# A change to a kernel

A Trainium2 kernel in Tile for eight cores. Each change is traced through the code before it is run; then its result is given, and at the end why.

## The inputs

From the reference program:

~~~python
kernel_name = 'mk_decoder_postln_d1_seqx_r4_7a6b06'
~~~

The reference program's inputs, by name, type and shape, before any split over the cores:

~~~text
x: bfloat16 [16, 256, 512]
ctx_2048: bfloat16 [16, 256, 512]
L0_attn_Wq: bfloat16 [512, 512]
L0_attn_Wk: bfloat16 [512, 512]
L0_attn_Wv: bfloat16 [512, 512]
L0_attn_Wo: bfloat16 [512, 512]
L0_attn_lambda_q1: bfloat16 [16]
L0_attn_lambda_k1: bfloat16 [16]
L0_attn_lambda_q2: bfloat16 [16]
L0_attn_lambda_k2: bfloat16 [16]
L0_attn_subln_weight: bfloat16 [32]
L0_xattn_Wq: bfloat16 [256, 256]
L0_xattn_bq: bfloat16 [256]
L0_xattn_Wk: bfloat16 [256, 256]
L0_xattn_bk: bfloat16 [256]
L0_xattn_Wv: bfloat16 [256, 256]
L0_xattn_bv: bfloat16 [256]
L0_xattn_Wo: bfloat16 [256, 256]
L0_xattn_bo: bfloat16 [256]
L0_ffn_W_up: bfloat16 [2048, 512]
L0_ffn_W_gate: bfloat16 [2048, 512]
L0_ffn_W_down: bfloat16 [512, 2048]
~~~

## The kernel

This version passes the check below.

~~~python
import math
import concourse.bass as bass
from concourse import mybir
from concourse.masks import make_identity
AF = mybir.ActivationFunctionType
ALU = mybir.AluOpType
AX = mybir.AxisListType
F32 = mybir.dt.float32
BF = mybir.dt.bfloat16
I32 = mybir.dt.int32
C8 = ("core_a", "core_b", "hbm")
GROUPS = [list(range(8))]
LAMBDA_INIT = 0.8 - 0.6 * math.exp(-0.3 * 12)
def input_shard_spec():
    return {
        "x": (C8, None, None),
        "ctx_2048": (C8, None, None),
        "L0_ffn_W_up": (C8, None),
        "L0_ffn_W_gate": (C8, None),
        "L0_ffn_W_down": (None, C8),
    }
class Kernel:
    def __init__(self, tc, ins, outs, const, work, pt_pool, sc, pv, mm):
        self.tc, self.nc, self.ins, self.outs = tc, tc.nc, ins, outs
        self.const, self.work, self.pt_pool = const, work, pt_pool
        self.sc, self.pv, self.mm = sc, pv, mm
    def load_t(self, name, ap, rows, cols):
        t = self.const.tile([128, cols // 128, rows], BF, name=name)
        self.nc.sync.dma_start_transpose(out=t[:], in_=ap)
        return t
    def setup(self):
        nc, c, ins = self.nc, self.const, self.ins
        self.xT = [None, None]
        self.wu = c.tile([128, 512], BF, name="wu")
        nc.vector.memset(self.wu[:], 0.0)
        lam = c.tile([16, 4], BF, name="lam")
        for i, n in enumerate(("q1", "k1", "q2", "k2")):
            nc.scalar.dma_start(out=lam[:, i:i + 1], in_=ins["L0_attn_lambda_" + n].rearrange("(p o) -> p o", o=1))
        self.xT[0] = self.load_t("xT0", ins["x"][0], 256, 512)
        self.wqT = c.tile([128, 4, 512], BF, name="wqT")
        self.wkT = c.tile([128, 4, 512], BF, name="wkT")
        for lo, hi in ((0, 128), (128, 512)):
            nc.sync.dma_start_transpose(out=self.wqT[:, :, lo:hi], in_=ins["L0_attn_Wq"][lo:hi, :])
            nc.sync.dma_start_transpose(out=self.wkT[:, :, lo:hi], in_=ins["L0_attn_Wk"][lo:hi, :])
            if lo == 0:
                self.wvT = self.load_t("wvT", ins["L0_attn_Wv"][:, :], 512, 512)
        self.xT[1] = self.load_t("xT1", ins["x"][1], 256, 512)
        self.bqk = c.tile([128, 2, 2], BF, name="bqk")
        for i, n in enumerate(("bq", "bk")):
            nc.gpsimd.dma_start(out=self.bqk[:, i, :], in_=ins["L0_xattn_" + n].rearrange("(j p) -> p j", p=128))
        self.bvb = c.tile([128, 256], BF, name="bvb")
        nc.gpsimd.dma_start(out=self.bvb[:], in_=ins["L0_xattn_bv"].rearrange("(o f) -> o f", o=1).partition_broadcast(128))
        subw = c.tile([128, 1], BF, name="subw")
        for q in range(4):
            nc.gpsimd.dma_start(out=subw[32 * q:32 * q + 32, :], in_=ins["L0_attn_subln_weight"].rearrange("(p o) -> p o", o=1))
        self.bo = c.tile([128, 256], BF, name="bo")
        nc.gpsimd.memset(self.bo[:], 0.0)
        nc.gpsimd.dma_start(out=self.bo[0:1, :], in_=ins["L0_xattn_bo"].rearrange("(o f) -> o f", o=1))
        self.ones0 = c.tile([128, 512], BF, name="ones0")
        nc.gpsimd.memset(self.ones0[:], 0.0)
        nc.gpsimd.memset(self.ones0[0:1, :], 1.0)
        self.xn, self.cx = [], []
        for b in range(2):
            self.xn.append(c.tile([128, 2, 512], BF, name=f"xn{b}"))
            self.cx.append(c.tile([128, 2, 512], BF, name=f"cx{b}"))
        self.mask = c.tile([128, 2], F32, name="mask")
        nc.vector.memset(self.mask[:, 0:1], 0.0)
        nc.vector.memset(self.mask[:, 1:2], 1.0)
        for q in range(4):
            nc.vector.memset(self.mask[32 * q:32 * q + 16, 0:1], 1.0)
            nc.vector.memset(self.mask[32 * q:32 * q + 16, 1:2], 0.0)
        self.ident = c.tile([128, 128], BF, name="ident")
        make_identity(nc, self.ident[:])
        self.ones = c.tile([128, 128], F32, name="ones")
        nc.gpsimd.memset(self.ones[:], 1.0)
        self.mhalf = c.tile([128, 2], F32, name="mhalf")
        nc.gpsimd.memset(self.mhalf[:], -0.5)
        self.vA = [c.tile([128, 2, 16, 33], BF, name=f"vA{b}") for b in range(2)]
        self.vX = [c.tile([128, 4, 16, 17], BF, name=f"vX{b}") for b in range(2)]
        for b in range(2):
            nc.gpsimd.memset(self.vA[b][:, :, :, 32:33], 1.0)
            nc.gpsimd.memset(self.vX[b][:, :, :, 16:17], 1.0)
        lp = c.tile([16, 2], F32, name="lp")
        lv = lam[:].rearrange("p (a b) -> p a b", b=2)
        nc.vector.tensor_tensor(lp[:], lv[:, :, 0], lv[:, :, 1], ALU.mult)
        ps = self.mm.tile([128, 512], F32, name="mm")
        nc.tensor.matmul(ps[:, 0:2], self.ones[0:16, :], lp[:], start=True, stop=True)
        self.warm(self.sc.tile([128, 2, 512], F32, name="sc")[:, 0, :], 14)
        le = c.tile([128, 2], F32, name="le")
        nc.scalar.activation(le[:], ps[:, 0:2], AF.Exp)
        self.neglam = c.tile([128, 1], F32, name="neglam")
        nc.vector.scalar_tensor_tensor(self.neglam[:], le[:, 1:2], -LAMBDA_INIT, le[:, 0:1], ALU.add, ALU.subtract)
        self.subw = c.tile([128, 1], F32, name="subwf")
        nc.vector.tensor_scalar(self.subw[:], subw[:], 1.0 - LAMBDA_INIT, None, ALU.mult)
        self.bqkf = c.tile([128, 2, 2], F32, name="bqkf")
        nc.vector.tensor_copy(self.bqkf[:], self.bqk[:])
    def setup_late(self):
        ins = self.ins
        nc, c = self.nc, self.const
        self.woT = self.load_t("woT", ins["L0_attn_Wo"][:, :], 512, 512)
        self.xwqT = self.load_t("xwqT", ins["L0_xattn_Wq"][:, :], 256, 256)
        self.xwkT = self.load_t("xwkT", ins["L0_xattn_Wk"][:, :], 256, 256)
        self.xwvT = self.load_t("xwvT", ins["L0_xattn_Wv"][:, :], 256, 256)
        self.xwoT = self.load_t("xwoT", ins["L0_xattn_Wo"][:, :], 256, 256)
        for t, n, b in ((self.xn, "x", 0), (self.cx, "ctx_2048", 0), (self.xn, "x", 1), (self.cx, "ctx_2048", 1)):
            nc.sync.dma_start(out=t[b][:], in_=ins[n][b].rearrange("(a p) e -> p a e", p=128))
        self.raw = c.tile([128, 3, 1024], BF, name="raw")
        for i, (n, rows, cols) in enumerate((("up", 256, 512), ("gate", 256, 512), ("down", 512, 256))):
            nc.sync.dma_start_transpose(
                out=self.raw[:, i, :].rearrange("p (k r) -> p k r", r=rows), in_=ins["L0_ffn_W_" + n][:, :])
    def ffn_weights(self):
        tc, nc, c = self.tc, self.nc, self.const
        junk = c.tile([128, 1024], BF, name="junk")
        part = c.tile([128, 3], F32, name="part")
        for i in range(3):
            nc.vector.scalar_tensor_tensor(junk[:], self.raw[:, i, :], -1.0, self.raw[:, i, :], ALU.mult, ALU.max, accum_out=part[:, i:i + 1])
            yield 0, 2
        ps = self.mm.tile([128, 512], F32, name="mm")
        nc.tensor.matmul(ps[:, 0:3], self.ones[:], part[:], start=True, stop=True)
        mine = c.tile([128, 8], F32, name="mine")
        nc.vector.memset(mine[:], 0.0)
        nc.vector.tensor_copy(mine[:, 0:3], ps[:, 0:3])
        every = c.tile([128, 8, 8], F32, name="every")
        with tc.collective(replica_groups=GROUPS, shared_outs=[every[:]], sems=1) as cc:
            n = cc.remote_dma_broadcast_einops(every[:], mine[:], remote_sem=cc.sems[0], repeat="R p f -> S p R f")
            cc.wait_inc(cc.sems[0], n, acquire=[every[:]])
        tot = c.tile([128, 8], F32, name="tot")
        nc.vector.tensor_reduce(tot[:], every[:].rearrange("p r f -> p f r"), AX.X, ALU.add)
        s = c.tile([128, 3], F32, name="s")
        nc.vector.tensor_scalar(s[:], tot[:, 0:3], 1.0 / (2048 * 512), 1e-8, ALU.mult, ALU.add)
        thr = c.tile([128, 2, 3], F32, name="thr")
        nc.vector.tensor_scalar(thr[:, 0, :], s[:], 0.5, None, ALU.mult)
        nc.vector.tensor_scalar(thr[:, 1, :], s[:], -0.5, None, ALU.mult)
        self.hsu = thr[:, 0, 0:1]
        cs = c.tile([128, 1], F32, name="cs")
        nc.vector.tensor_tensor(cs[:], thr[:, 0, 0:1], s[:, 1:2], ALU.mult)
        self.cs = c.tile([128, 1], F32, name="cs2")
        nc.vector.tensor_tensor(self.cs[:], cs[:], s[:, 2:3], ALU.mult)
        yield 100, 4
        q = self.raw
        for i in range(3):
            nc.vector.tensor_scalar(junk[:], q[:, i, :], thr[:, 0, i:i + 1], None, ALU.is_gt)
            nc.vector.tensor_scalar(q[:, i, :], q[:, i, :], thr[:, 1, i:i + 1], None, ALU.is_lt)
            nc.vector.tensor_tensor(q[:, i, :], junk[:], q[:, i, :], ALU.subtract)
            yield 0, 2
        self.wg = c.tile([128, 8, 3, 1024], BF, name="wg")
        with tc.collective(replica_groups=GROUPS, shared_outs=[self.wg[:]], sems=1) as cc:
            n = cc.remote_dma_broadcast_einops(self.wg[:], q[:], remote_sem=cc.sems[0], repeat="R p a f -> S p R a f")
            cc.wait_inc(cc.sems[0], n, acquire=[self.wg[:]])
        yield 0, 0
    def rsqrt(self, v, n):
        nc, w = self.nc, self.work
        y = w.tile([128, n], F32, name=f"rs_y{n}")
        t = w.tile([128, n], F32, name=f"rs_t{n}")
        if n <= 2:
            nc.gpsimd.tensor_tensor(y[:], v, self.mhalf[:, 0:n], ALU.pow)
            return y
        nc.vector.tensor_scalar(t[:].bitcast(I32), v.bitcast(I32), 1, None, ALU.logical_shift_right)
        nc.vector.tensor_scalar(y[:].bitcast(I32), t[:].bitcast(I32), -1.0, float(0x5F3759DF), ALU.mult, ALU.add)
        for _ in range(3):
            nc.vector.tensor_tensor(t[:], y[:], y[:], ALU.mult)
            nc.vector.scalar_tensor_tensor(t[:], t[:], -0.5, v, ALU.mult, ALU.mult)
            nc.vector.scalar_tensor_tensor(y[:], t[:], 1.5, y[:], ALU.add, ALU.mult)
        return y
    def layernorm(self, ps, out):
        nc, w = self.nc, self.work
        st = w.tile([128, 6], F32, name="ln_st")
        mv = w.tile([128, 2], F32, name="ln_mv")
        ve = w.tile([128, 1], F32, name="ln_ve")
        nc.vector.bn_stats(st[:], ps)
        nc.vector.bn_aggr(mv[:], st[:])
        nc.vector.tensor_scalar(ve[:], mv[:, 1:2], 1e-5, None, ALU.add)
        r = self.rsqrt(ve[:], 1)
        yield
        nc.vector.tensor_scalar(out, ps, mv[:, 0:1], r[:, 0:1], ALU.subtract, ALU.mult)
    def a_proj_qk(self, b, j):
        nc, c = self.nc, self.const
        xT = self.xT[b]
        for which, wT in (("q", self.wqT), ("k", self.wkT)):
            ps = self.mm.tile([128, 512], F32, name="mm")
            for k in range(4):
                nc.tensor.matmul(ps[:, 0:256], wT[:, k, j * 128:j * 128 + 128], xT[:, k, :], start=k == 0, stop=k == 3)
            if which == "q":
                t = c.tile([128, 2, 256], BF, name=f"qA{b}{j}")
                for s in range(2):
                    nc.vector.tensor_scalar(t[:, s, :], ps[:, 0:256], self.mask[:, s:s + 1], None, ALU.mult)
                self.qA[b, j] = t
            else:
                t = c.tile([128, 256], BF, name=f"kA{b}{j}")
                nc.vector.tensor_copy(t[:], ps[:, 0:256])
                self.kA[b, j] = t
            yield 440, 0
    def a_proj_v(self, b):
        nc = self.nc
        for st in range(2):
            ps = self.mm.tile([128, 512], F32, name="mm")
            for k in range(4):
                nc.tensor.matmul(ps[:], self.xT[b][:, k, st * 128:st * 128 + 128], self.wvT[:, k, :], start=k == 0, stop=k == 3)
            nc.vector.tensor_copy(self.vA[b][:, st, :, 0:32], ps[:].rearrange("p (h e) -> p h e", e=32))
            yield 860, 0
    def warm(self, ps, n):
        for _ in range(n):
            self.nc.tensor.matmul(ps, self.wu[:, 0:128], self.wu[:], start=True, stop=True)
    def a_steps(self, b):
        nc, w = self.nc, self.work
        at = self.const.tile([128, 2, 16, 32], BF, name=f"at{b}")
        ms = self.const.tile([128, 2, 16], F32, name=f"ms{b}")
        self.at[b], self.ms[b] = at, ms
        def pv_work(j, qp, pT):
            o = self.pv.tile([128, 2, 2, 2, 33], F32, name="pv")
            for tt in range(2):
                for hh in range(2):
                    h = 4 * j + 2 * qp + hh
                    for s in range(2):
                        for st in range(2):
                            nc.tensor.matmul(o[:, tt, hh, s, :], pT[:, st, hh, s, tt * 128:tt * 128 + 128],
                                             self.vA[b][:, st, h, :], start=st == 0, stop=st == 1)
                if tt == 0:
                    yield
            h0 = 4 * j + 2 * qp
            r = w.tile([128, 2, 2, 2], F32, name="a_r")
            nc.vector.reciprocal(r[:], o[:, :, :, :, 32])
            a2 = w.tile([128, 2, 2, 32], F32, name="a_2")
            a1 = w.tile([128, 2, 2, 32], F32, name="a_1")
            rr = [r[:, :, :, s:s + 1].broadcast_to([128, 2, 2, 32]) for s in range(2)]
            nc.vector.scalar_tensor_tensor(a2[:], o[:, :, :, 1, 0:32], self.neglam[:, 0:1], rr[1], ALU.mult, ALU.mult)
            nc.vector.tensor_tensor(a1[:], o[:, :, :, 0, 0:32], rr[0], ALU.mult)
            nc.vector.tensor_tensor(at[:, :, h0:h0 + 2, :], a1[:], a2[:], ALU.add)
            sq = w.tile([128, 2, 2, 32], F32, name="a_sq")
            nc.gpsimd.tensor_tensor(sq[:], at[:, :, h0:h0 + 2, :], at[:, :, h0:h0 + 2, :], ALU.mult)
            yield
            nc.vector.tensor_reduce(ms[:, :, h0:h0 + 2], sq[:], AX.X, ALU.add)
            self.a_done[b] += 1
        for j in range(4):
            for qp in range(2):
                q, kk = self.qA[b, j], self.kA[b, j]
                pT = self.pt_pool.tile([128, 2, 2, 2, 256], BF, name="pT")
                for st in range(2):
                    sc = self.sc.tile([128, 2, 512], F32, name="sc")
                    self.warm(sc[:, 0, :], self.spare)
                    for hh in range(2):
                        r = 32 * (2 * qp + hh)
                        nc.tensor.matmul(sc[:, hh, :], kk[r:r + 32, st * 128:st * 128 + 128],
                                         q[r:r + 32].rearrange("p s t -> p (s t)"), start=True, stop=True, tile_position=(r, 0))
                    nc.scalar.activation(pT[:, st].rearrange("p h s t -> p (h s t)"), sc[:].rearrange("p h t -> p (h t)"), AF.Exp, scale=0.25)
                    yield
                self.pv_queue.append(pv_work(j, qp, pT))
    def a_post(self, b):
        nc, w = self.nc, self.work
        at, ms = self.at[b], self.ms[b]
        if b == 0:
            nc.gpsimd.tensor_scalar(self.woT[:], self.woT[:], self.subw[:, 0:1], None, ALU.mult)
        aT = self.const.tile([128, 4, 256], BF, name="aT")
        for half in range(2):
            while self.a_done[b] < 4 * half + 4:
                yield 0, 1
            m = w.tile([128, 2, 8], F32, name="a_ms")
            nc.vector.tensor_scalar(m[:], ms[:, :, 8 * half:8 * half + 8], 1.0 / 32, 1e-5, ALU.mult, ALU.add)
            r = self.rsqrt(m[:].rearrange("p a h -> p (a h)"), 16)
            an = w.tile([128, 2, 256], BF, name="an")
            nc.vector.tensor_tensor(an[:].rearrange("p a (h e) -> p a h e", e=32), at[:, :, 8 * half:8 * half + 8, :],
                                    r[:].rearrange("p (a h) -> p a h", a=2).unsqueeze(3).broadcast_to([128, 2, 8, 32]), ALU.mult)
            yield 0, 2
            pt = self.mm.tile([128, 2, 256], BF, name="mm")
            for tt in range(2):
                for k in range(2):
                    nc.tensor.transpose(pt[:, k, tt * 128:tt * 128 + 128], an[:, tt, k * 128:k * 128 + 128], self.ident[:])
            nc.vector.tensor_copy(aT[:, 2 * half:2 * half + 2, :], pt[:])
            yield 280, 1
        x1 = self.const.tile([128, 2, 512], BF, name=f"x1{b}")
        self.x1[b] = x1
        for tt in range(2):
            ps = self.mm.tile([128, 512], F32, name="mm")
            nc.tensor.matmul(ps[:], self.ident[:], self.xn[b][:, tt, :], start=True, stop=False)
            for k in range(4):
                nc.tensor.matmul(ps[:], aT[:, k, tt * 128:tt * 128 + 128], self.woT[:, k, :], start=False, stop=k == 3)
            fin = self.layernorm(ps[:], x1[:, tt, :])
            next(fin)
            yield 1100, 1
            next(fin, None)
        yield 0, 1
        yield from self.x_q(b)
        self.x_ready[b] = True
    def x_kv(self, b):
        nc, c = self.nc, self.const
        cx = self.cx[b]
        for j in range(2):
            ps = self.mm.tile([128, 512], F32, name="mm")
            for k in range(2):
                nc.tensor.matmul(ps[:], self.xwkT[:, k, j * 128:j * 128 + 128], cx[:, k, :], start=k == 0, stop=k == 1)
            t = c.tile([128, 512], BF, name=f"kX{b}{j}")
            nc.vector.tensor_scalar(t[:], ps[:], self.bqkf[:, 1, j:j + 1], None, ALU.add)
            self.kX[b, j] = t
            yield 430, 0
        for st in range(4):
            ps = self.mm.tile([128, 512], F32, name="mm")
            for k in range(2):
                nc.tensor.matmul(ps[:, 0:256], cx[:, k, st * 128:st * 128 + 128], self.xwvT[:, k, :], start=k == 0, stop=k == 1)
            nc.vector.tensor_tensor(self.vX[b][:, st, :, 0:16], ps[:, 0:256].rearrange("p (h e) -> p h e", e=16),
                                    self.bvb[:].rearrange("p (h e) -> p h e", e=16), ALU.add)
            yield 220, 0
    def x_q(self, b):
        nc = self.nc
        for j in range(2):
            ps = self.mm.tile([128, 512], F32, name="mm")
            for k in range(2):
                nc.tensor.matmul(ps[:], self.xwqT[:, k, j * 128:j * 128 + 128], self.x1[b][:, k, :], start=k == 0, stop=k == 1)
            t = self.const.tile([128, 2, 512], BF, name=f"qX{b}{j}")
            for s in range(2):
                nc.vector.tensor_scalar(t[:, s, :], ps[:], self.bqkf[:, 0, j:j + 1], self.mask[:, s:s + 1], ALU.add, ALU.mult)
            self.qX[b, j] = t
            yield 430, 0
    def x_steps(self, b):
        nc, w = self.nc, self.work
        on = self.const.tile([128, 4, 2, 4, 2, 16], BF, name=f"at{b}")
        self.on[b] = on
        state = {}
        def pv_work(j, par, qp, pT):
            if qp == 0:
                state["o"] = self.pv.tile([128, 4, 4, 17], F32, name="pv")
            o = state["o"]
            for hh in range(2):
                qd = 2 * qp + hh
                h = 8 * j + 2 * qd + par
                for tt in range(4):
                    for st in range(4):
                        nc.tensor.matmul(o[:, tt, qd, :], pT[:, st, hh, tt * 128:tt * 128 + 128], self.vX[b][:, st, h, :],
                                         start=st == 0, stop=st == 3)
                    if tt % 2 == 1 and (hh, tt) != (1, 3):
                        yield
            if qp == 1:
                r = w.tile([128, 4, 4], F32, name="x_r")
                nc.vector.reciprocal(r[:], o[:, :, :, 16])
                nc.vector.tensor_tensor(on[:, :, j, :, par, :], o[:, :, :, 0:16], r[:].unsqueeze(3).broadcast_to([128, 4, 4, 16]), ALU.mult)
                self.x_done[b] += 1
            yield
        for j in range(2):
            for par in range(2):
                for qp in range(2):
                    kk, q = self.kX[b, j], self.qX[b, j]
                    pT = self.pt_pool.tile([128, 4, 2, 512], BF, name="pT")
                    for st in range(4):
                        sc = self.sc.tile([128, 2, 512], F32, name="sc")
                        self.warm(sc[:, 0, :], self.spare)
                        for hh in range(2):
                            r = 32 * (2 * qp + hh)
                            nc.tensor.matmul(sc[:, hh, :], kk[r:r + 32, st * 128:st * 128 + 128], q[r:r + 32, par, :],
                                             start=True, stop=True, tile_position=(r, 0))
                        nc.scalar.activation(pT[:, st].rearrange("p h t -> p (h t)"), sc[:].rearrange("p h t -> p (h t)"), AF.Exp, scale=0.25)
                        yield
                    self.pv_queue.append(pv_work(j, par, qp, pT))
    def x_post(self, b):
        nc, w = self.nc, self.work
        on, x1 = self.on[b], self.x1[b]
        oT = w.tile([128, 2, 512], BF, name="tT")
        onf = on[:].rearrange("p t j q a e -> p t (j q a e)")
        for j in range(2):
            while self.x_done[b] < 2 * j + 2:
                yield 0, 1
            pt = self.mm.tile([128, 512], BF, name="mm")
            for tt in range(4):
                nc.tensor.transpose(pt[:, tt * 128:tt * 128 + 128], onf[:, tt, j * 128:j * 128 + 128], self.ident[:])
            nc.vector.tensor_copy(oT[:, j, :], pt[:])
            yield 280, 1
        x2 = self.const.tile([128, 2, 512], BF, name=f"x2{b}")
        self.x2[b] = x2
        x2T = w.tile([128, 4, 256], BF, name="tT")
        for ot in range(2):
            ps = self.mm.tile([128, 512], F32, name="mm")
            nc.tensor.matmul(ps[:], self.bo[:, ot * 128:ot * 128 + 128], self.ones0[:], start=True, stop=False)
            nc.tensor.matmul(ps[:], self.ident[:], x1[:, ot, :], start=False, stop=False)
            for k in range(2):
                nc.tensor.matmul(ps[:], self.xwoT[:, k, ot * 128:ot * 128 + 128], oT[:, k, :], start=False, stop=k == 1)
            fin = self.layernorm(ps[:], x2[:, ot, :])
            next(fin)
            yield 860, 1
            next(fin, None)
        yield 0, 1
        for tt in range(2):
            pt = self.mm.tile([128, 4, 128], BF, name="mm")
            for k in range(4):
                nc.tensor.transpose(pt[:, k, :], x2[:, tt, k * 128:k * 128 + 128], self.ident[:])
            nc.vector.tensor_copy(x2T[:, :, tt * 128:tt * 128 + 128], pt[:])
        self.x2T[b] = x2T
        yield 560, 1
    def ffn(self, b):
        nc, w = self.nc, self.work
        x2, x2T = self.x2[b], self.x2T[b]
        hT = self.const.tile([128, 16, 256], BF, name="hT")
        for R in range(8):
            if self.tail:
                pair = self.sc.tile([128, 2, 512], F32, name="sc")
                pg_t = self.mm.tile([128, 512], F32, name="mm")
                pu, pg = pair[:, 0, :], pg_t[:]
            else:
                pu_t = self.mm.tile([128, 512], F32, name="mm")
                pg_t = self.mm.tile([128, 512], F32, name="mm")
                pu, pg = pu_t[:], pg_t[:]
            for i, p in ((0, pu), (1, pg)):
                wv = self.wg[:, R, i, :].rearrange("p (k r) -> p k r", r=256)
                for half in range(2):
                    for k in range(4):
                        nc.tensor.matmul(p[:, half * 256:half * 256 + 256], wv[:, k, half * 128:half * 128 + 128], x2T[:, k, :],
                                         start=k == 0, stop=k == 3)
                    if half == 0:
                        yield 440, 0
                if i == 0:
                    th = w.tile([128, 512], F32, name="th")
                    nc.scalar.activation(th[:], pu, AF.Tanh, scale=self.hsu)
                    a = w.tile([128, 512], F32, name="silu")
                    nc.vector.scalar_tensor_tensor(a[:], th[:], 1.0, pu, ALU.add, ALU.mult)
                else:
                    nc.vector.scalar_tensor_tensor(hT[:, 2 * R:2 * R + 2, :].rearrange("p a t -> p (a t)"), pg, self.cs[:, 0:1], a[:], ALU.mult, ALU.mult)
                yield 440, 0
        for tt in range(2):
            ps = self.mm.tile([128, 512], F32, name="mm")
            nc.tensor.matmul(ps[:], self.ident[:], x2[:, tt, :], start=True, stop=False)
            for et in range(16):
                wd = self.wg[:, et // 2, 2, :].rearrange("p (a d) -> p a d", a=2)
                nc.tensor.matmul(ps[:], hT[:, et, tt * 128:tt * 128 + 128], wd[:, et % 2, :], start=False, stop=et == 15)
                if et % 2 == 1 and et != 15:
                    yield 430, 0
            y = w.tile([128, 512], BF, name="y")
            fin = self.layernorm(ps[:], y[:])
            next(fin)
            yield 430, 0
            next(fin, None)
            self.send(b, tt, y)
    def run(self):
        self.qA, self.kA, self.at, self.ms, self.x1, self.kX, self.qX, self.on, self.x2, self.x2T = ({} for _ in range(10))
        self.pv_queue = []
        self.a_done, self.x_done, self.x_ready = [0, 0], [0, 0], [False, False]
        self.tail = False
        self.spare = 0
        def drain(g):
            for _ in g:
                pass
        slot = 0
        budget = 0
        bg = []
        def turn(ns):
            nonlocal budget
            budget = min(budget + ns, ns + 400)
            for e in list(bg):
                if callable(e[1]):
                    if e[0] > slot or not e[2]():
                        continue
                    e[1] = e[1]()
                while budget > 0 and e[0] <= slot:
                    r = next(e[1], None)
                    if r is None:
                        bg.remove(e)
                        break
                    budget -= r[0]
                    e[0] = max(e[0], slot + r[1])
                if budget <= 0:
                    break
            self.spare = max(0, min(ns, budget)) // 213
        def pv_chunk():
            while self.pv_queue:
                if next(self.pv_queue[0], "end") == "end":
                    self.pv_queue.pop(0)
                    continue
                break
        yes = lambda: True
        drain(self.a_proj_qk(0, 0))
        bg += [
            [1, lambda: self.a_proj_qk(0, 1), yes],
            [1, lambda: self.a_proj_qk(0, 2), yes],
            [1, lambda: self.a_proj_qk(0, 3), yes],
            [5, lambda: self.a_proj_qk(1, 0), yes],
            [5, lambda: self.a_proj_v(1), yes],
            [9, lambda: self.a_post(0), lambda: self.a_done[0] >= 4],
            [5, lambda: self.a_proj_qk(1, 1), yes],
            [5, lambda: self.x_kv(0), yes],
            [5, lambda: self.a_proj_qk(1, 2), yes],
            [5, lambda: self.a_proj_qk(1, 3), yes],
            [25, lambda: self.a_post(1), lambda: self.a_done[1] >= 4],
            [26, lambda: self.ffn_weights(), yes],
            [34, lambda: self.x_kv(1), yes],
            [40, lambda: self.x_post(0), lambda: self.x_done[0] >= 2],
            [40, lambda: self.ffn(0), lambda: 0 in self.x2T],
            [76, lambda: self.x_post(1), lambda: self.x_done[1] >= 2],
            [76, lambda: self.ffn(1), lambda: 1 in self.x2T],
        ]
        for steps, ready in ((self.a_steps(0), lambda: True), (self.a_steps(1), lambda: (1, 0) in self.kA),
                             (self.x_steps(0), lambda: self.x_ready[0]), (self.x_steps(1), lambda: self.x_ready[1])):
            while not ready():
                pv_chunk()
                turn(800)
                if self.spare:
                    self.warm(self.sc.tile([128, 2, 512], F32, name="sc")[:, 0, :], self.spare)
                slot += 1
            for _ in steps:
                if slot == 1:
                    drain(self.a_proj_v(0))
                pv_chunk()
                turn(450)
                slot += 1
        self.tail = True
        while self.pv_queue or bg:
            if self.pv_queue:
                drain(self.pv_queue.pop(0))
            turn(900)
            slot += 1
    def send(self, b, tt, y):
        tc, nc = self.tc, self.nc
        yg = self.work.tile([128, 8, 512], BF, name="yg")
        with tc.collective(replica_groups=GROUPS, shared_outs=[yg[:]], sems=1) as cc:
            n = cc.remote_dma_broadcast_einops(yg[:], y[:], remote_sem=cc.sems[0], repeat="R p f -> S p R f")
            cc.wait_inc(cc.sems[0], n, acquire=[yg[:]])
        out = self.outs[0].rearrange("(r b) (a p) e -> b a p r e", b=2, p=128)
        nc.sync.dma_start(out=out[b, tt], in_=yg[:])
def kernel(tc, ins, outs):
    nc = tc.nc
    P = bass.MemoryType.PSUM
    with (
        nc.allow_non_contiguous_dma("small parameter vectors"),
        tc.tile_pool(name="const", bufs=1) as const,
        tc.tile_pool(name="work", bufs=2) as work,
        tc.tile_pool(name="pt", bufs=3) as pt_pool,
        tc.tile_pool(name="sc", bufs=2, space=P) as sc,
        tc.tile_pool(name="pv", bufs=2, space=P) as pv,
        tc.tile_pool(name="mm", bufs=2, space=P) as mm,
    ):
        k = Kernel(tc, ins, outs, const, work, pt_pool, sc, pv, mm)
        E = mybir.EngineType
        with tc.manual_schedule(engines={E.PE, E.Activation, E.DVE, E.Pool}):
            k.setup()
            k.setup_late()
            k.run()
~~~

## The check

Each version is built for the chip and then run in the instruction-level simulator with its race detector on. The run must end, and the outputs must be finite and agree with the reference within bounds. A version can fail by a data race, a semaphore race, a deadlock, NaN or inf, wrong values, a read of memory that it has not written, or a refusal by the build. The simulator fills memory that was never written with NaN and refuses most reads of bytes that still belong to an earlier tile. Tile gives a tile its slot at its first write; tiles of one tag take their slots in the order in which the code first writes them, while other ready work may be reordered; a deadlock over slots is found when the kernel is built. The race detector takes semaphore waits and drains, with what follows from them, as order. Queue order serves between TensorE's matmuls and transposes, except in the row-tile case below; on another engine it does not order a compute instruction's write after an earlier compute instruction's read, whatever the distance. It also counts as data races, when nothing orders them, two engines on one PSUM bank and 32-partition quadrant, reads included; two matmuls from different row tiles of one tiling mode into one bank and quadrant; and two Pool instructions in which different Q7 cores both read or both write the same 16 partitions, the cores being counted from each operand's start partition. A wait on an engine's compute instruction covers its earlier compute instructions. Most reads of SBUF or PSUM bytes last written under another tensor's name are refused, padding included.

## Change 1, to the kernel above

~~~diff
--- before.py
+++ after.py
@@ -76,10 +76,14 @@
         self.mhalf = c.tile([128, 2], F32, name="mhalf")
         nc.gpsimd.memset(self.mhalf[:], -0.5)
         self.vA = [c.tile([128, 2, 16, 33], BF, name=f"vA{b}") for b in range(2)]
-        self.vX = [c.tile([128, 4, 16, 17], BF, name=f"vX{b}") for b in range(2)]
+        self.vX = [c.tile([128, 4, 16, 32], BF, name=f"vX{b}") for b in range(2)]
         for b in range(2):
             nc.gpsimd.memset(self.vA[b][:, :, :, 32:33], 1.0)
-            nc.gpsimd.memset(self.vX[b][:, :, :, 16:17], 1.0)
+            nc.gpsimd.memset(self.vX[b][:], 0.0)
+        self.onesX = c.tile([128, 2, 32], BF, name="onesX")
+        nc.vector.memset(self.onesX[:], 0.0)
+        for par in range(2):
+            nc.vector.memset(self.onesX[:, par, 16 * par:16 * par + 16], 1.0)
         lp = c.tile([16, 2], F32, name="lp")
         lv = lam[:].rearrange("p (a b) -> p a b", b=2)
         nc.vector.tensor_tensor(lp[:], lv[:, :, 0], lv[:, :, 1], ALU.mult)
@@ -110,10 +114,10 @@
                 out=self.raw[:, i, :].rearrange("p (k r) -> p k r", r=rows), in_=ins["L0_ffn_W_" + n][:, :])
     def ffn_weights(self):
         tc, nc, c = self.tc, self.nc, self.const
-        junk = c.tile([128, 1024], BF, name="junk")
+        junk = self.work.tile([128, 512], F32, name="th")[:].bitcast(BF)
         part = c.tile([128, 3], F32, name="part")
         for i in range(3):
-            nc.vector.scalar_tensor_tensor(junk[:], self.raw[:, i, :], -1.0, self.raw[:, i, :], ALU.mult, ALU.max, accum_out=part[:, i:i + 1])
+            nc.vector.scalar_tensor_tensor(junk, self.raw[:, i, :], -1.0, self.raw[:, i, :], ALU.mult, ALU.max, accum_out=part[:, i:i + 1])
             yield 0, 2
         ps = self.mm.tile([128, 512], F32, name="mm")
         nc.tensor.matmul(ps[:, 0:3], self.ones[:], part[:], start=True, stop=True)
@@ -139,9 +143,9 @@
         yield 100, 4
         q = self.raw
         for i in range(3):
-            nc.vector.tensor_scalar(junk[:], q[:, i, :], thr[:, 0, i:i + 1], None, ALU.is_gt)
+            nc.vector.tensor_scalar(junk, q[:, i, :], thr[:, 0, i:i + 1], None, ALU.is_gt)
             nc.vector.tensor_scalar(q[:, i, :], q[:, i, :], thr[:, 1, i:i + 1], None, ALU.is_lt)
-            nc.vector.tensor_tensor(q[:, i, :], junk[:], q[:, i, :], ALU.subtract)
+            nc.vector.tensor_tensor(q[:, i, :], junk, q[:, i, :], ALU.subtract)
             yield 0, 2
         self.wg = c.tile([128, 8, 3, 1024], BF, name="wg")
         with tc.collective(replica_groups=GROUPS, shared_outs=[self.wg[:]], sems=1) as cc:
@@ -296,8 +300,10 @@
             ps = self.mm.tile([128, 512], F32, name="mm")
             for k in range(2):
                 nc.tensor.matmul(ps[:, 0:256], cx[:, k, st * 128:st * 128 + 128], self.xwvT[:, k, :], start=k == 0, stop=k == 1)
-            nc.vector.tensor_tensor(self.vX[b][:, st, :, 0:16], ps[:, 0:256].rearrange("p (h e) -> p h e", e=16),
-                                    self.bvb[:].rearrange("p (h e) -> p h e", e=16), ALU.add)
+            hv = lambda ap: ap.rearrange("p (h a e) -> p h a e", a=2, e=16)
+            vv = self.vX[b][:, st].rearrange("p (h a) e -> p h a e", a=2)
+            for par in range(2):
+                nc.vector.tensor_tensor(vv[:, :, par, 16 * par:16 * par + 16], hv(ps[:, 0:256])[:, :, par, :], hv(self.bvb[:])[:, :, par, :], ALU.add)
             yield 220, 0
     def x_q(self, b):
         nc = self.nc
@@ -312,56 +318,51 @@
             yield 430, 0
     def x_steps(self, b):
         nc, w = self.nc, self.work
-        on = self.const.tile([128, 4, 2, 4, 2, 16], BF, name=f"at{b}")
-        self.on[b] = on
+        oT = self.const.tile([128, 2, 512], BF, name="oT")
+        self.oT[b] = oT
         state = {}
-        def pv_work(j, par, qp, pT):
-            if qp == 0:
-                state["o"] = self.pv.tile([128, 4, 4, 17], F32, name="pv")
-            o = state["o"]
-            for hh in range(2):
-                qd = 2 * qp + hh
-                h = 8 * j + 2 * qd + par
-                for tt in range(4):
-                    for st in range(4):
-                        nc.tensor.matmul(o[:, tt, qd, :], pT[:, st, hh, tt * 128:tt * 128 + 128], self.vX[b][:, st, h, :],
-                                         start=st == 0, stop=st == 3)
-                    if tt % 2 == 1 and (hh, tt) != (1, 3):
+        def pv_work(j, par, pTs):
+            if par == 0:
+                state["o"] = self.pv.tile([128, 512], F32, name="pv")
+                state["s"] = self.pv.tile([128, 512], F32, name="pv")
+                for k in "os":
+                    nc.tensor.matmul(state[k][:], self.wu[:, 0:128], self.wu[:], start=True, stop=False)
+            for st in range(4):
+                for k in "os":
+                    for qd in range(4):
+                        h = 8 * j + 2 * qd + par
+                        lhsT = self.vX[b][:, st, h, :] if k == "o" else self.onesX[:, par, :]
+                        nc.tensor.matmul(state[k][32 * qd:32 * qd + 32, :], lhsT, pTs[qd // 2][:, st, qd % 2, :],
+                                         start=False, stop=par == 1 and st == 3, tile_position=(0, 32 * qd))
+                    if (st, k) != (3, "s"):
                         yield
-            if qp == 1:
-                r = w.tile([128, 4, 4], F32, name="x_r")
-                nc.vector.reciprocal(r[:], o[:, :, :, 16])
-                nc.vector.tensor_tensor(on[:, :, j, :, par, :], o[:, :, :, 0:16], r[:].unsqueeze(3).broadcast_to([128, 4, 4, 16]), ALU.mult)
-                self.x_done[b] += 1
+            if par == 1:
+                r = w.tile([128, 512], F32, name="th")
+                nc.vector.reciprocal(r[:], state["s"][:])
+                nc.vector.tensor_tensor(oT[:, j, :], state["o"][:], r[:], ALU.mult)
+                self.x_done[b] += 2
             yield
         for j in range(2):
             for par in range(2):
+                pTs = []
                 for qp in range(2):
                     kk, q = self.kX[b, j], self.qX[b, j]
                     pT = self.pt_pool.tile([128, 4, 2, 512], BF, name="pT")
+                    pTs.append(pT)
                     for st in range(4):
                         sc = self.sc.tile([128, 2, 512], F32, name="sc")
-                        self.warm(sc[:, 0, :], self.spare)
                         for hh in range(2):
                             r = 32 * (2 * qp + hh)
                             nc.tensor.matmul(sc[:, hh, :], kk[r:r + 32, st * 128:st * 128 + 128], q[r:r + 32, par, :],
                                              start=True, stop=True, tile_position=(r, 0))
                         nc.scalar.activation(pT[:, st].rearrange("p h t -> p (h t)"), sc[:].rearrange("p h t -> p (h t)"), AF.Exp, scale=0.25)
                         yield
-                    self.pv_queue.append(pv_work(j, par, qp, pT))
+                self.pv_queue.append(pv_work(j, par, pTs))
     def x_post(self, b):
         nc, w = self.nc, self.work
-        on, x1 = self.on[b], self.x1[b]
-        oT = w.tile([128, 2, 512], BF, name="tT")
-        onf = on[:].rearrange("p t j q a e -> p t (j q a e)")
-        for j in range(2):
-            while self.x_done[b] < 2 * j + 2:
-                yield 0, 1
-            pt = self.mm.tile([128, 512], BF, name="mm")
-            for tt in range(4):
-                nc.tensor.transpose(pt[:, tt * 128:tt * 128 + 128], onf[:, tt, j * 128:j * 128 + 128], self.ident[:])
-            nc.vector.tensor_copy(oT[:, j, :], pt[:])
-            yield 280, 1
+        oT, x1 = self.oT[b], self.x1[b]
+        while self.x_done[b] < 4:
+            yield 0, 1
         x2 = self.const.tile([128, 2, 512], BF, name=f"x2{b}")
         self.x2[b] = x2
         x2T = w.tile([128, 4, 256], BF, name="tT")
@@ -427,7 +428,7 @@
             next(fin, None)
             self.send(b, tt, y)
     def run(self):
-        self.qA, self.kA, self.at, self.ms, self.x1, self.kX, self.qX, self.on, self.x2, self.x2T = ({} for _ in range(10))
+        self.qA, self.kA, self.at, self.ms, self.x1, self.kX, self.qX, self.oT, self.x2, self.x2T = ({} for _ in range(10))
         self.pv_queue = []
         self.a_done, self.x_done, self.x_ready = [0, 0], [0, 0], [False, False]
         self.tail = False
@@ -505,7 +506,7 @@
             slot += 1
     def send(self, b, tt, y):
         tc, nc = self.tc, self.nc
-        yg = self.work.tile([128, 8, 512], BF, name="yg")
+        yg = self.pt_pool.tile([128, 8, 512], BF, name="pT")
         with tc.collective(replica_groups=GROUPS, shared_outs=[yg[:]], sems=1) as cc:
             n = cc.remote_dma_broadcast_einops(yg[:], y[:], remote_sem=cc.sems[0], repeat="R p f -> S p R f")
             cc.wait_inc(cc.sems[0], n, acquire=[yg[:]])
~~~

### Trace

1. The hunks in order.
- setup: `vX` grows from 17 to 32 columns per head and is zeroed. New `onesX` [128,2,32] is set on VectorE.
- ffn_weights: `junk` moves from a const tile to work tag `th`, bitcast to BF. Its three uses follow.
- x_kv: one add per `st` becomes two, one per `par`, into column halves of `vX`.
- x_steps: `on` becomes `oT` (const tag `oT`, bufs=1). Each `pv_work` now takes a list of two `pT` tiles and uses two `pv` banks, with column-tiled matmuls. `warm` goes from the score loop. `x_done` rises by 2 per `j`. `r` uses tag `th`.
- x_post: the transposes go, and it waits for `x_done` of 4.
- run: the dict is renamed.
- send: `yg` moves from work to `pt_pool` tag `pT`.

2. Does the wider `vX` hold defined values? `nc.gpsimd.memset(self.vX[b][:], 0.0)` covers everything. x_kv then writes `vv[:, :, par, 16*par:16*par+16]`: an even head goes to columns 0..15, an odd head to 16..31. The other half stays 0. The view `"p (h a) e -> p h a e"` gives h=8, a=2, and `hv` of 256 columns gives 8·2·16. Shapes agree at [128,8,16]. One input is PSUM (`ps`) and the other SBUF (`bvb`), which VectorE may take.

3. Does `onesX` match? It is zeroed, then for par 0 columns 0..15 become 1, and for par 1 columns 16..31. All of it is VectorE work, and tensor tracking orders PE behind it.

4. `junk`: 512 F32 is 2048 bytes, and the bitcast gives 1024 BF. Its slot is taken at the first `scalar_tensor_tensor` and kept until the last `ALU.subtract`. Tag `th` has two slots, so `r` in x_steps still has the other one. A second `r` waits only for the multiply that read the first, which is earlier on VectorE. `th` in ffn shares the tag at the same size, and its code needs `self.wg`, so it follows `junk`. No cycle shows here.

5. The accumulation in the `pv` banks. `nc.tensor.matmul(state[k][:], self.wu[:, 0:128], self.wu[:], start=True, stop=False)` writes zeros over 128×512, so the bits are set in all four quadrants. The Trainium skill's PSUM page says that a matmul without `first_mm` adds where the bit is set, so every later `start=False` adds. The four outputs start at partitions 0, 32, 64, 96 with `tile_position=(0, 32*qd)`: one row tile (K=128), different column tiles, which may share a bank. The row-tile hazard does not arise.

6. Indices. h = 8j+2qd+par lands at row 32qd+16par+e, which is 16h+e−128j, the row that `xwoT` expects. For par 0, rows 16..31 of each quadrant get zero from both `vX` and `onesX`; par 1 fills them. The sum row is therefore positive when `reciprocal` runs after par 1. `pTs[qd // 2][:, st, qd % 2, :]` picks qp and hh correctly. The values come out right.

7. Can two `pv` slots serve both tiles? At j=0 `o` and `s` take both. At j=1 the first matmuls wait for the VectorE reads of j=0, which depend only on PE work traced before. That closes.

8. `oT` with one slot: its writer for b=1 waits for the reads in x_post(0). Those matmuls become eligible at `x_done[0]` = 4, early in x_steps(1), long before the 16 steps of b=1 j=0 finish. Nothing in the printed lines makes that a cycle.

9. Now `pT`: bufs=3, 8 KiB each. How many are alive? Name the tiles of j=0: A0, A1 (par 0) and B0, B1 (par 1). `self.pv_queue.append(pv_work(j, par, pTs))` now stands outside the qp loop, so no reader of A0 is even traced until A1 is complete. After the eight steps of A, the append happens on resume and step B0 st0 follows. The loop in run calls `pv_chunk()` once per step, and it advances one yield.

10. The chunks of pv_work A are: 1 = st0 o, 2 = st0 s, 3 = st1 o, 4 = st1 s, 5 = st2 o, 6 = st2 s, 7 = st3 o, 8 = st3 s (the final yield). If the queue is otherwise empty, the trace reads: B0 st0, chunk 1; B0 st1, chunk 2; B0 st2, chunk 3; B0 st3, chunk 4; B1 st0, chunk 5; B1 st1, chunk 6; B1 st2, chunk 7; B1 st3, chunk 8. Leftover items of a_steps in the queue only push the chunks later.

11. B0's first activation takes the third slot. B1's first activation (st0) needs the slot of A0 or A1. A0 is read for qd 0 and 1 and A1 for qd 2 and 3 in every chunk, through chunk 8. So neither is released until chunk 8, and the B1 st0 activation waits for chunk 8.

12. Can PE reach chunk 8? The scores of B1 st0 take `sc` slot x and those of st1 take slot y (tag `sc`, bufs=2). The scores of B1 st2 need slot x, which the activation of B1 st0 must read first. That activation waits for chunk 8. Chunks 7 and 8 stand behind the scores of B1 st2 on PE.

13. Might another order break the circle? `tc.manual_schedule(engines={E.PE, E.Activation, E.DVE, E.Pool})` names PE and Activation, which by its name keeps the written order there; its body is not printed. In that order the circle is: B1 st2 scores → B1 st0 activation → release of A0 → chunk 7/8 → B1 st2 scores. Only if PE work could be lifted past the blocked scores would chunks 7 and 8 run.

14. Did the old code have it? There each item held one `pT`, appended after each qp. Its four chunks were traced during the next qp's four steps, so two or three tiles sufficed. The new grouping needs four.

15. send: `yg` is 8·512·2 = 8192 bytes, the size of a `pT` slot, so the tag does not grow. It adds another claimant to the three slots, which can only tighten them. `reciprocal` and the multiply read PSUM banks after the last matmul through tracked dependencies.

16. Weighing: arithmetic, PSUM flags and operand rules appear sound. The slot count of `pT` does not fit the new pairing: four tiles are needed before the first pair is freed, three exist, and the two `sc` slots keep PE from reaching the freeing matmuls. The expected first failure is a slot deadlock, found when the kernel is built. The residual doubt is the freedom of the scheduler under `manual_schedule`.

Verdict before the run: it deadlocks (chance of passing: 11 in 100).

### Result

The version deadlocked.

~~~text
concourse.bass_interp.DeadlockException: Deadlock detected!
Tile pT_1305 (needed by I-1309, InstActivation from kernel.py::358) is waiting for a slot of tag 'pT' (without tag= or offset=, a tile's tag is its name) of pool 'pt' (bufs=3); all of that tag's slots are held by pT_1082, pT_1187, pT_1247.
Tile sc_1325 (needed by I-1326, InstMatmult from kernel.py::356) is waiting for a slot of tag 'sc' (without tag= or offset=, a tile's tag is its name) of pool 'sc' (bufs=2); all of that tag's slots are held by sc_1306, sc_1317.
If the tiles on a line above must be live at the same time, raise bufs= for their tag or give some of them another tag.
Core 0, ins I-1320, InstActivation from kernel.py::358 deadlocked waiting for instruction I-1309, InstActivation from kernel.py::358 to start in instruction I-1320
Core 0, ins I-1327, InstMatmult from kernel.py::356 deadlocked waiting for instruction I-1326, InstMatmult from kernel.py::356 to start in instruction I-1327
Core 0, ins I-1328, InstActivation from kernel.py::358 deadlocked waiting for instruction I-1327, InstMatmult from kernel.py::356 to complete in instruction I-1328
Core 0, ins I-1328, InstActivation from kernel.py::358 deadlocked waiting for instruction I-1326, InstMatmult from kernel.py::356 to complete in instruction I-1328
Core 0, ins I-1328, InstActivation from kernel.py::358 deadlocked waiting for instruction I-1320, InstActivation from kernel.py::358 to start in instruction I-1328
Core 0, ins I-1329, InstMatmult from kernel.py::335 deadlocked waiting for instruction I-1327, InstMatmult from kernel.py::356 to start in instruction I-1329
Core 0, ins I-1330, InstMatmult from kernel.py::335 deadlocked waiting for instruction I-1329, InstMatmult from kernel.py::335 to start in instruction I-1330
Core 0, ins I-1331, InstMatmult from kernel.py::335 deadlocked waiting for instruction I-1330, InstMatmult from kernel.py::335 to start in instruction I-1331
[cut]
~~~

## Trying a fix

Steps 9 to 13 found this: B1's first activation, I-1309, wants pT_1305 while pT_1082, pT_1187 and pT_1247 are A0, A1 and B0; I-1326 is the B1 st2 score matmul, lacking an `sc` slot. The `pt` pool needs a fourth buffer.

~~~diff
--- before.py
+++ after.py
@@ -520,5 +520,5 @@
         tc.tile_pool(name="const", bufs=1) as const,
         tc.tile_pool(name="work", bufs=2) as work,
-        tc.tile_pool(name="pt", bufs=3) as pt_pool,
+        tc.tile_pool(name="pt", bufs=4) as pt_pool,
         tc.tile_pool(name="sc", bufs=2, space=P) as sc,
         tc.tile_pool(name="pv", bufs=2, space=P) as pv,
~~~

B1 takes the fourth slot, and chunk 8 of A is traced before the next pair's first activation, so that pair reuses A0 and A1. The slot adds 8192 bytes per partition: about 207,650 in all, under the usable space of about 212,800 and below the original's 212,000, since `yg` left `work`. The first `send` should fall in the tail, after the last pair is drained. A fault hidden in the column-tiled accumulation or in `oT` remains the main risk. Chance of passing: 86 in 100.

The patched version passed the check.

The pass shows that a fourth `pT` slot breaks the circle, and that no later fault shows in the check. The run reports neither the space total nor where the first `send` falls. The patched version was not run on a chip. The patch cures the fault and keeps the whole change, at 8192 more bytes per partition. Untried: `pv_work` could issue all reads of the first tile (`qd` 0 and 1) before those of the second, within three slots.

## Why change 1 failed

A slot returns only after the last use of its tile. On engines that keep the written order, that use must not stand behind work that itself waits for the slot. The message bears out both the held slots and the engine order; that the reads come late follows from the code.

Before the change, each queued item read one tile and was appended after each `qp`, so its reads were issued during the next `qp` pass and three slots were enough.

On a chip. The build stops while the instructions are being ordered, so no program exists and nothing reaches a chip.

The trace in hindsight. Steps 9 to 12 hold and decided the case. Step 13 rested on the unprinted body of `manual_schedule`, and the message settles that doubt: I-1329 waits for I-1327 to start, and I-1320 for I-1309. Step 8's "long before" was an estimate that the failing build did not settle. The patched version keeps the one-slot `oT` and passes, so that slot closes no circle there.

To carry over. When a change makes one queued consumer read several tiles of a tag, count the tiles written before the consumer's last read is issued. Compare that with `bufs`, and check whether a second slot tag holds up the engine that must issue that read.
